# A change to a kernel

A Trainium2 kernel in raw Bass. Each change is traced through the code before it is run; then its result is given, and at the end why.

## The inputs

The reference program's inputs, by name, type and shape:

~~~text
x: float32 [12500, 256]
src: int32 [200000]
dst: int32 [200000]
L0_gnn_W_pre: float32 [256, 256]
L0_gnn_b_pre: float32 [256]
L0_gnn_W1: float32 [256, 256]
L0_gnn_b1: float32 [256]
L0_gnn_W2: float32 [256, 256]
L0_gnn_b2: float32 [256]
L0_gnn_W_post: float32 [256, 256]
L0_gnn_b_post: float32 [256]
L1_gnn_weight: float32 [256, 256]
L1_gnn_attn_l: float32 [4, 64]
L1_gnn_attn_r: float32 [4, 64]
~~~

## The kernel

This version passes the check below. Parts that the changes do not touch are left out, as marked.

~~~python
import math
from collections import defaultdict
from contextlib import ExitStack
import numpy as np
import concourse.bass as bass
from concourse import mybir
from concourse.alu_op_type import AluOpType as ALU
ACT = mybir.ActivationFunctionType
AX = mybir.AxisListType
F32 = mybir.dt.float32
F16 = mybir.dt.float16
I32 = mybir.dt.int32
N = 12500
E = 200000
D = 256
H = 4
EPS = 1e-5
NT = 98
NPAD = NT * 128
NC = 1563
NBLK = 49
# ... lines 22 to 28 stand in the diff
GT = 26
NQ = 4
NGC = (ND + NQ - 1) // NQ
HT_ = NT // 2
W0 = 128
BC = 2
CG = 16
# ... lines 36 to 39 left out
GR = 8
# ... lines 41 to 43 left out
NG = 13
XG = 6
HG = 64
# ... lines 47 to 56 left out
NLO, NHI = windows()
# ... lines 58 to 60 left out
NCS = int(np.nonzero(NLO < 256 * max(DB1, DB2))[0].max()) + 1
G = (NCS + CG - 1) // CG
GP = (G + 3) // 4 * 4
def group_windows():
# ... lines 65 to 72 left out
    for g in range(G):
        q = (128 * CG * g + 0.5) / E
        sd = 5.0 * N * math.sqrt(q * (1 - q) / E)
        glo.append(max(0, math.floor(N * q - sd - 2)))
        ghi.append(min(N - 1, math.ceil(N * q + sd + 2)))
    return np.array(lo), np.array(hi) - np.array(lo) + 1, np.array(glo), np.array(ghi)
JLO, JW, GLO, GHI = group_windows()
# ... lines 80 to 90 stand in the diff
    win[2, :CG] = JW - 1
    win[3, :G], win[4, :G] = GLO, GHI
    bsel = np.zeros((128, 128), np.float32)
    bsel[np.arange(128) // CG * CG, np.arange(128)] = 1.0
    sel = np.zeros((16, 8, 128), np.float32)
# ... lines 96 to 117 left out
    def op(self, eng, fn, w=(), sig=None, k=1):
        self.q[eng].append((tuple(w), fn, sig, k))
        if sig is not None:
            assert self.owner.setdefault(sig, eng) == eng
            self.n[sig] += k
            return (sig, self.n[sig])
        return None
    def dma(self, eng, out, in_, w=(), sig=None):
        return self.op(eng, lambda e: e.dma_start(out, in_), w, sig, 16)
    def replay(self, name, e, sems):
        seen = defaultdict(int)
        for w, fn, sig, k in self.q[name]:
# ... lines 130 to 138 left out
def gnn_program(nc, x, src, dst, w_pre, b_pre, w1, b1, w2, b2, w_post, b_post, wgt, att_l, att_r,
                cst, win, sel, tri, gst, gbase, iok, bsel, out):
    ctx = ExitStack()
    early = ExitStack()
    pre = ExitStack()
    cv = ExitStack()
    sc1 = ExitStack()
    sc2 = ExitStack()
    ga_ = ExitStack()
    def sb(name, shape, dt, c=ctx):
        return c.enter_context(nc.sbuf_tensor(name, shape, dt))
    t1d = nc.dram_tensor("t1d", [NPAD, RW], F16, kind="Internal").ap()
# ... lines 151 to 157 stand in the diff
    op, dma = Q.op, Q.dma
    DI = sb("DI", [128, NG, 128], I32, early)
    SI = sb("SI", [128, NG, 128], I32, early)
# ... lines 161 to 166 stand in the diff
    TI2 = sb("TI2", [128, 512], I32, early)
    LOH = sb("LOH", [128, NC], F16, early)
    HIH = sb("HIH", [128, NC], F16, early)
    IO16 = sb("IO16", [128, 16, HG], F16, early)
    OL = [sb(f"OL{i}", [128, 16, HG], F16, early) for i in range(2)]
    OH = [sb(f"OH{i}", [128, HW, HG], F16, early) for i in range(2)]
# ... lines 173 to 178 left out
    SELT = sb("SELT", [16, 8, 128], F32, early)
    CNT = sb("CNT", [16, NPAD // 16], F32, early)
# ... lines 181 to 192 left out
    WLO = sb("WLO", [4, 2, D], F16, early)
    SF = sb("SF", [128, D], F32, early)
    SE = sb("SE", [128, D], I32, early)
    SINV = sb("SINV", [128, D], F32, early)
    SCOL = sb("SCOL", [128, 2], F32, early)
    ONES = sb("ONES", [128, 128], F32, early)
    ATT = sb("ATT", [128, 2, D], F32, early)
# ... lines 200 to 206 stand in the diff
    idh = sb("idh", [128, 128], F16)
    ioh = sb("ioh", [128, W0], F16)
    RELD = sb("RELD", [128, G * CG], F16)
    OFS = sb("OFS", [1, GP], I32)
    BAS = sb("BAS", [1, GP], F32)
    TOTE = sb("TOTE", [1, 1], F32)
    SRCI = sb("SRCI", [128, NCS], I32)
    DINV = sb("DINV", [128, NT], F32)
    DINV2 = sb("DINV2", [128, NT], F32)
    WC = sb("WC", [128, 2, D], F32)
# ... lines 217 to 219 left out
    WA = sb("WA", [128, 2, 8], F32)
    B3T = sb("B3T", [128, D], F32)
    B3 = B3T[0:3, :]
    B2H = sb("B2H", [4, D], F16)
# ... lines 224 to 229 stand in the diff
    IOK = sb("IOK", [128, 2, GN * HT_], F16)
    GVIO = sb("GVIO", [128, NGC], F32)
    ZR = sb("ZR", [1, 512], F16)
    EPST = sb("EPST", [128, 1], F32)
    XR = [sb(f"XR{i}", [128, 4, D], F32, pre) for i in range(XG)]
    ST = [sb(f"ST{i}", [128, 4, 6], F32, pre) for i in range(2)]
    MV = sb("MV", [128, NT, 2], F32, pre)
    GB_ = sb("GB_", [NQ * GT, NGC + 1], F32, pre)
    GSZ = sb("GSZ", [NQ * GT, NGC], F32, pre)
    GSI = sb("GSI", [NQ * GT, NGC], I32, pre)
# ... lines 240 to 244 left out
    SM = [sb(f"SM{i}", [128, NT], F32, pre) for i in range(8)]
    DHL = sb("DHL", [128, 2, NT], F16, pre)
# ... lines 247 to 249 left out
    PS = [ctx.enter_context(nc.psum_tensor(f"PS{i}", [128, 512], F32)) for i in range(8)]
    ld_cst = dma("sp", CST[:], cst, sig="ld_cst")
# ... lines 252 to 277 left out
    ld_src = load_edges(src, SI, [m_si], "ld_src")
# ... lines 279 to 310 left out
    trd = transposes(dcast, None)
# ... lines 312 to 324 left out
    for k in range(4):
        c0, n = 512 * k, ncols(k)
        ps = PS[k][:, 0:n]
# ... lines 328 to 347 left out
               sig="d_pre")
        op("dve", lambda e, c0=c0, n=n: e.tensor_copy(LOH[:, c0:c0 + n], TI[:, 0:n]), [l], sig="d_pre")
        hrel = op("dve", lambda e, c0=c0, n=n: e.tensor_tensor(HIH[:, c0:c0 + n], TI2[:, 0:n], CW[:, c0:c0 + n],
                                                               op=ALU.subtract), [h, ld_win], sig="d_pre")
# ... lines 352 to 358 stand in the diff
                t = op("pe", lambda e, jb=jb, ib=ib: e.transpose(
                    PS[4][:, 256 * jb + 128 * ib:256 * jb + 128 * ib + 128], WP[:, ib, 128 * jb:128 * jb + 128], idf),
                    [ld_w] + sum(rel_tok.values(), []), sig="p_pre")
        t = op("pe", lambda e: e.transpose(PS[5][:, 0:2], BPK[:], idf[0:2, 0:2]), sig="p_pre")
        return t
    wt = wtr()
    wpt = op("act", lambda e: e.copy(WPT[:].rearrange("p k f -> p (k f)"), PS[4][:, :]), [wt], sig="a_pre")
# ... lines 366 to 383 left out
    for k in range(4):
        c0, n = 512 * k, min(ncols(k), NCS - 512 * k)
        if n > 0:
            srci = op("act", lambda e, k=k, c0=c0, n=n: e.copy(SRCI[:, c0:c0 + n], PS[k][:, 0:n]), [strd[k]], sig="a_pre")
# ... lines 388 to 427 left out
    hist_tok = []
    def hist_step(i):
        c0 = HG * i
# ... lines 431 to 439 left out
        for c in range(c0, c0 + n):
            kp = 128 if c < NC - 1 else 64
            h0 = int(HI0[c])
            parts = []
# ... lines 444 to 466 left out
    w_done = None
    for i in range(NH):
        hist_step(i)
        stats_step(i)
        if i == 3:
            w_done = scales()
# ... lines 473 to 479 left out
    for s in range(8):
        degp = op("pe", lambda e, s=s: e.matmul(PS[4][:, 0:NT], SELT[:, s, :], CNT[:, s::8], start=(s == 0), stop=(s == 7)),
                  [cnt, ld_w, ("d_pre", Q.n["d_pre"])], sig="p_pre")
    deg, var, ra, rb, ta, tb = SM[0], SM[1], SM[2], SM[3], SM[4], SM[5]
# ... lines 484 to 504 left out
    gsi = op("dve", lambda e: e.tensor_scalar(GSI[:], PS[5][0:NQ * GT, 256:256 + NGC], float(E - 128), None, op0=ALU.min),
             sig="d_pre")
    flat = lambda a: a.rearrange("(e k) -> e k", k=1)
    for c in range(NGC):
        for t_, a_ in ((GS, src), (GD, dst)):
            ld_grp = op("pool", lambda e, t_=t_, a_=a_, c=c: e.indirect_dma_start(
                out=t_[:, c, :], out_offset=None, in_=flat(a_),
                in_offset=bass.IndirectOffsetOnAxis(ap=GSI[:, c:c + 1], axis=0)), [gsi], sig="ld_grp", k=16)
    def rsq(root, val, tok, t):
        a = op("dve", lambda e: e.reciprocal(root[:], root[:]), [tok], sig="d_pre")
        a = op("dve", lambda e: e.tensor_tensor(t[:], root[:], root[:], op=ALU.mult), [a], sig="d_pre")
        a = op("dve", lambda e: e.tensor_tensor(t[:], t[:], val[:], op=ALU.mult), [a], sig="d_pre")
# ... lines 517 to 523 stand in the diff
    di = rsq(ra, deg, sd, ta)
    aa = op("dve", lambda e: e.scalar_tensor_tensor(AA[:], rb[:], 2048.0, ra[:], op0=ALU.mult, op1=ALU.mult), [di, rs],
            sig="d_pre")
    ab = op("dve", lambda e: e.scalar_tensor_tensor(BB[:], MV[:, :, 0], -1.0, AA[:], op0=ALU.mult, op1=ALU.mult), [aa],
            sig="d_pre")
    c1 = op("dve", lambda e: e.tensor_copy(DHL[:, 0, :], ra[:]), sig="d_pre")
    c2 = op("dve", lambda e: e.tensor_tensor(DHL[:, 1, :], ra[:], DHL[:, 0, :], op=ALU.subtract), [c1], sig="d_pre")
# ... lines 531 to 535 left out
    for g in range(25):
# ... lines 537 to 539 left out
        for j in range(nt):
            i = 4 * g + j
            hi, lo = T[:, i, 0:256], T[:, i, LOF:LOF + 256]
            kind = "DDAC"[j]
# ... lines 544 to 614 left out
    ld_b = ("ld_b", Q.n["ld_b"])
    pre_end = [gvio, keyt, t1done, st_sd, ld_b, w_done, srci, dv2, ("p_pre", Q.n["p_pre"]), ("a_pre", Q.n["a_pre"])]
    pre.close()
    GB = [sb(f"GB{i}", [128, BC, RW], F16, cv) for i in range(GR)]
    OW = [sb(f"OW{i}", [128, OB, WO], F16, cv) for i in range(OR)]
    ACC = sb("ACC", [128, 2, RN + WN], F32, cv)
    ASD = sb("ASD", [128, 2, 256], F32, cv)
    ADJ = [sb(f"ADJ{i}", [128, HT_, 128], F16, cv) for i in range(2)]
    OHL = sb("OHL", [128, GT, 128], F16, cv)
    OHK = [sb(f"OHK{i}", [128, 2, GN * HT_], F16, cv) for i in range(OKR)]
# ... lines 625 to 631 stand in the diff
        for eng in engines:
            Q.q[eng].append((tuple(toks), None, None, 0))
    join(pre_end)
    op("pool", lambda e: e.memset(DS[:, 257:258], 0.0), sig="ms_d")
    dsz = ("ms_d", 1)
    AG = [PS[i][:, 0:2 * WN].rearrange("p (h n) -> p h n", h=2) for i in range(2)]
    CP = [PS[i][0:2, 2 * WN:3 * WN] for i in range(2)]
    DB = PS[3]
    BLD = [PS[4], PS[5]]
    PX = PS[7]
# ... lines 642 to 648 stand in the diff
                try:
                    next(todo[0])
                    return
# ... lines 652 to 654 left out
        cols = [(0, 0), (1, 128), (0, lof), (1, lof + 128)]
        ncs = int(np.nonzero(NLO < 256 * dblk)[0].max()) + 1
        nb = (ncs + BC - 1) // BC
        ng = (ncs + CG - 1) // CG
        gw = [int((JLO + JW)[min(CG, ncs - CG * g) - 1]) for g in range(ng)]
# ... lines 660 to 666 stand in the diff
        def onehots(u):
            n = min(OB, ncs - OB * u)
            j = OB * u % CG
            w = int(JW[j:j + n].max())
            war = [pe_tok[min(OB * (u - OR) + OB, ncs) // BC - 1]] if u >= OR else []
            oh_tok[u] = op("dve", lambda e: e.tensor_tensor(
                OW[u % OR][:, 0:n, 0:w], ioh[:, 0:w].unsqueeze(1).to_broadcast([128, n, w]),
                RELD[:, OB * u:OB * u + n].unsqueeze(2).to_broadcast([128, n, w]), op=ALU.is_equal), war, sig="d_oh")
        def begin(B):
# ... lines 676 to 681 left out
            for j in range(2):
                t = 2 * B + j
                for i, (hf, c0) in enumerate(cols):
                    m = op("pe", lambda e, j=j, t=t, i=i, hf=hf, c0=c0: e.matmul(
                        PX[:, 256 * hf + 128 * j:256 * hf + 128 * j + 128], tv[:, t, c0:c0 + 128], idh[:],
                        start=(j == 0 and i == 0), stop=(j == 1 and i == 3)), hold["x"] + tready(t),
                        sig="p_in" if j == 1 and i == 3 else None)
            e1 = op("act", lambda e: e.copy(ACC[:, :, 256 * k:256 * k + 256], PX[:].rearrange("p (h n) -> p h n", h=2)),
                    [m] + hold[("as", k)], sig="a_in")
            hold["x"] = [e1]
            init[B] = [e1]
# ... lines 693 to 699 stand in the diff
                        OFS[0:1, g:g + 4], engines=[mybir.EngineType.DVE], min_val=0, max_val=RN - 1)[1]
                op("dve", load)
            w = gw[g]
            bank = AG[g % 2]
            cb = CP[g % 2]
            def agg(e):
                o = ACC[:, :, bass.ds(regs["v"][g % 4], w)]
                return e.tensor_tensor(o, o, bank[:, :, 0:w], op=ALU.add)
            def dsum(e):
                o = CACC[0:2, bass.ds(regs["v"][g % 4], w)]
                return e.tensor_tensor(o, o, cb[:, 0:w], op=ALU.add)
# ... lines 711 to 716 stand in the diff
                    for tl in [ACC[:]] + ([CACC[0:2, :].unsqueeze(1)] if ly == 1 else []):
                        a = op("dve", lambda e, tl=tl: e.tensor_tensor(tl[:, :, 0:WN], tl[:, :, 0:WN], tl[:, :, RN:RN + WN],
                                                                       op=ALU.add), [a], sig="d_ad")
                        a = op("dve", lambda e, tl=tl: e.memset(tl[:, :, RN:RN + WN], 0.0), [a], sig="d_ad")
            for B in range(dblk):
                if last[B] == g:
                    k = B % SL
                    c = slice(256 * k, 256 * k + 256)
                    todo.append(epilogue(B, ("as", k), ACC[:, :, c], CACC[:, c] if ly == 1 else None, a))
        def sparse(b):
            cs = list(range(BC * b, min(ncs, BC * b + BC)))
            w = ([pe_tok[b - GR]] if b >= GR else []) + (start if b == 0 else [])
            for c in cs:
                rdy = op("pool", lambda e, c=c: e.indirect_dma_start(
                    out=GB[b % GR][:, c - BC * b, 0:rw], out_offset=None, in_=table,
                    in_offset=bass.IndirectOffsetOnAxis(ap=SRCI[:, c:c + 1], axis=0)), w, sig=f"ld_g{b % GR}", k=16)
            for c in cs:
# ... lines 734 to 740 stand in the diff
                        for B in blocks[u] if u < ng else ():
                            if B not in init:
# ... lines 743 to 748 stand in the diff
                if ly == 1:
                    mms.insert(1, (CP[g % 2][:, n0:n0 + wd], gb[:, 256:LOF + 257:LOF]))
                for i, (o, l) in enumerate(mms):
                    z = i == len(mms) - 1
# ... lines 753 to 759 stand in the diff
        bp_tok, ba_tok, cv_tok, ohd = {}, {}, {}, {}
        dense_ev = {}
        def dense_onehots(n):
            p, i = steps[n]
            t, h = parts[p]
# ... lines 765 to 790 left out
        def products(p, i):
# ... lines 792 to 797 left out
            for m in range(m0, m1):
                s = HT_ * h + m
                for c0 in (0, lof):
                    fin = h == 1 and m == HT_ - 1 and c0 == lof
# ... lines 802 to 869 left out
        hold["bld"] = [ba_tok[S - 1], ba_tok[S - 2]]
        hold["open"] = [("d_ad", Q.n["d_ad"])]
    WID = sb("WID", [128, CG], F32, sc1)
    BLH = CSD[0:1, 0:2 * G].rearrange("p (k g) -> p k g", g=G)
# ... lines 874 to 880 stand in the diff
    ld_wid = dma("sp", WID[:], win[2, 0:CG].partition_broadcast(128), sig="ld_wid")
    op("dve", lambda e: e.memset(VIO[:], 0.0), sig="d_v")
    vio = [ld_wid, ("d_v", 1)]
    for k, (g0, g1) in enumerate((u, min(G, u + DW)) for u in range(0, G, DW)):
# ... lines 885 to 890 left out
        op("dve", lambda e, k=k, d=d: e.tensor_reduce(VIO[:, k:k + 1], d, axis=AX.XY, op=ALU.max), [v], sig="d_v")
        v = op("dve", lambda e, r=r, d=d: e.tensor_scalar(d, r, -1.0, None, op0=ALU.mult), [("d_v", Q.n["d_v"])], sig="d_v")
        vio = [op("dve", lambda e, k=k, d=d: e.tensor_reduce(VIO[:, 4 + k:5 + k], d, axis=AX.XY, op=ALU.max), [v], sig="d_v")]
    for k in range(2):
        a_, b_ = (BLH[:, 0, :], BAS[:, 0:G]) if k == 0 else (BAS[:, 0:G], BLH[:, 1, :])
        v = op("dve", lambda e, a_=a_, b_=b_: e.tensor_tensor(DEV1,
# ... lines 897 to 906 stand in the diff
    hold["asd"] = [("d_v", Q.n["d_v"])]
    flag_tok = op("dve", lambda e: e.tensor_scalar(FLAG[:], VRW[:, 128:129], 0.0, None, op0=ALU.is_gt), [v], sig="d_v")
    tok1 = {}
# ... lines 910 to 916 stand in the diff
        yield
        for j in range(2):
            z = PS[6][:, 256 * j:256 * j + 256]
            op("pe", lambda e, j=j, z=z: e.matmul(z, cs_[:, 128 * j:128 * j + 128], B3, start=True, stop=False),
               [ev, ld_sd] + hold["z"])
# ... lines 922 to 924 left out
        hold[key] = [m]
        done.add(B)
        yield
# ... lines 928 to 934 stand in the diff
            h = op("dve", lambda e, j=j: e.tensor_copy(ts[:, j, 0:256], t3[j][:]), [v] + hold[("t2s", zk)], sig="d_z")
# ... lines 936 to 942 stand in the diff
    st_t2 = [(f"st_t2{i}", Q.n[f"st_t2{i}"]) for i in range(2)]
    sc1.close()
# ... lines 945 to 951 stand in the diff
    H2 = WC
    XCS = B3T
    join(st_t2 + [("d_ad", Q.n["d_ad"]), ("d_v", Q.n["d_v"])])
    TV2 = T[:].rearrange("p t r -> p (t r)")[:, 0:NT * RW2].rearrange("p (t r) -> p t r", r=RW2)
    tld = {}
    for g in range(14):
        nt = 7
        tld[g] = dma("sp", TV2[:, 7 * g:7 * g + nt, :],
                     t2d[896 * g:896 * g + 128 * nt, :].rearrange("(j p) r -> p j r", p=128), sig=f"ld_t{g}")
    hold2 = defaultdict(list)
    tok2 = {}
# ... lines 963 to 969 stand in the diff
            ld_x = dma("sp", xt[:], x[256 * B:256 * B + 256, :].rearrange("(j p) d -> p j d", p=128), hold2[("xt", k)],
                       sig=f"ld_y{k}")
        else:
            z = op("dve", lambda e: e.memset(xt[:, 1, :], 0.0), hold2[("xt", k)], sig="d_e2")
            dma("sp", xt[:, 0, :], x[256 * B:256 * B + 128, :], hold2[("xt", k)], sig=f"ld_y{k}")
            ld_x = dma("sp", xt[0:84, 1, :], x[256 * B + 128:N, :], [z], sig=f"ld_y{k}")
# ... lines 976 to 983 left out
        hold[key] = [m]
# ... lines 985 to 990 left out
        for j in range(2):
# ... lines 992 to 994 left out
            for fb in range(2):
                m = op("pe", lambda e, j=j, y=y, fb=fb: e.matmul(y, z2[:, fb, 128 * j:128 * j + 128], WPO[:, fb, :],
                                                                 start=False, stop=(fb == 1)), [zr], sig="p_e2")
        hold2["z2"] = [m]
        hold2[("s4", k)] = [m]
        yield
        for j in range(2):
# ... lines 1002 to 1008 stand in the diff
        for j in range(2):
            v = op("dve", lambda e, j=j: e.bn_stats(ST2[k][:, j, :], x1s[:, j, :]), [v], sig="d_e2")
        for j in range(2):
            u = op("dve", lambda e, j=j: e.bn_aggr(MV2[k][:, j, :], ST2[k][:, j, :]), [v] + hold2[("rs", k)], sig="d_e2")
        u = op("dve", lambda e: e.tensor_scalar(va, MV2[k][:, :, 1], EPS, None, op0=ALU.add), [u], sig="d_e2")
        yield
# ... lines 1015 to 1019 left out
        u = op("dve", lambda e: e.tensor_scalar(t1, t1, -0.5, 1.5, op0=ALU.mult, op1=ALU.add), [u], sig="d_e2")
        u = op("dve", lambda e: e.tensor_tensor(ro, ro, t1, op=ALU.mult), [u], sig="d_e2")
        u = op("dve", lambda e: e.scalar_tensor_tensor(nm, MV2[k][:, :, 0], -1.0, ro, op0=ALU.mult, op1=ALU.mult), [u],
               sig="d_e2")
        yield
        for j in range(2):
# ... lines 1026 to 1032 stand in the diff
                m = op("pe", lambda e, j=j, hf=hf: e.transpose(PX[:, 256 * hf + 128 * j:256 * hf + 128 * j + 128],
                                                               h2[:, j, 128 * hf:128 * hf + 128], idf), [v] + hold["x"],
                       sig="p_e2")
        hold2["h2"] = [m]
        busy.add("x")
        yield
# ... lines 1039 to 1042 left out
        for j in range(2):
            for hf in range(2):
                m = op("pe", lambda e, j=j, hf=hf: e.matmul(PS[2][:, 8 * j:8 * j + 8], ht[:, hf, j, :], WA[:, hf, :],
                                                            start=(hf == 0), stop=(hf == 1)), [v] + hold["y"], sig="p_e2")
        hold2["htw"] = [m]
        hold["y"] = [m]
        yield
        al = AL[:, 2 * B:2 * B + 2, :] if B < 4 else ALS[k][:]
        v = op("act", lambda e: e.copy(al.rearrange("p t k -> p (t k)"), PS[2][:, 0:16]), [m] + hold2[("al", k)], sig="a_e2")
# ... lines 1052 to 1060 stand in the diff
                v = op("act", lambda e, j=j: e.copy(XCS[:], PS[2][:, 256:512]), [m] + hold2["xc"], sig="a_e2")
# ... lines 1062 to 1166 stand in the diff
    deg_d = nc.dram_tensor("deg_d", [N, 1], F32, kind="Internal").ap()
    tab_d = nc.dram_tensor("tab_d", [N, D], F32, kind="Internal").ap()
    agg_d = nc.dram_tensor("agg_d", [N, D], F32, kind="Internal").ap()
    x1_d = nc.dram_tensor("x1_d", [N, D], F32, kind="Internal").ap()
    xt_d = nc.dram_tensor("xt_d", [N, D + 8], F32, kind="Internal").ap()
# ... lines 1172 to 1315 left out
    section(N // SE_, [
# ... lines 1317 to 1319 left out
        ("pool", lambda e, i: e.indirect_dma_start(out=g_ra[:], out_offset=None, in_=xt_d,
                                                   in_offset=bass.IndirectOffsetOnAxis(ap=g_sc[:, 0:1], axis=0))),
        ("pool", lambda e, i: e.indirect_dma_start(out=g_rb[:], out_offset=None, in_=xt_d,
                                                   in_offset=bass.IndirectOffsetOnAxis(ap=g_dc[:, 0:1], axis=0))),
# ... lines 1324 to 1337 left out
    for k, (count, steps) in enumerate(sections):
        group = k if count > N // SE_ else "t"
        sig, per, at, ndma = [], defaultdict(int), [], defaultdict(int)
        for eng, _ in steps:
# ... lines 1342 to 1352 left out
    def section_done(e, sems, k):
        sig, per, at, base = plan[k]
        s = sig[-1][0]
        e.wait_ge(sems[s], base.get(s, 0) + sections[k][0] * per[s])
    def general(eng, e, sems):
        for k, (count, steps) in enumerate(sections):
            sig, per, at, base = plan[k]
# ... lines 1360 to 1362 left out
            def body(i):
                for u, (en, fn) in enumerate(steps):
                    if en != eng:
                        continue
                    if u > 0:
                        s = sig[u - 1][0]
                        e.wait_ge(sems[s], i * per[s] + (base.get(s, 0) + at[u - 1]))
                        e.sem_inc(sems[f"s{group}_go_{eng}"], 1)
                    fn(e, i).then_inc(sems[sig[u][0]], sig[u][1])
                if steps[0][0] == eng:
                    s = sig[-1][0]
                    e.wait_ge(sems[s], i * per[s] + (base.get(s, 0) + per[s]))
# ... lines 1375 to 1386 left out
    def run_engine(name, e):
        Q.replay(name, e, sems)
        e.wait_ge(sems[st_o[0]], st_o[1])
# ... lines 1390 to 1393 left out
    def _(e):
        run_engine("sp", e)
    @block.scalar
    def _(e):
        run_engine("act", e)
    @block.gpsimd
    def _(e):
        run_engine("pool", e)
    @block.vector
    def _(e):
        run_engine("dve", e)
    @block.tensor
    def _(e):
# ... lines 1407 to 1411 left out
def kernel(**inputs):
# ... lines 1413 to 1422 left out
    for name, a in arrays.items():
        args.append(nc.dram_tensor(name, a.shape, _mybir.dt.from_np(a.dtype), kind="ExternalInput").ap())
    args.append(nc.dram_tensor("out_0", (N, D), _mybir.dt.float32, kind="ExternalOutput").ap())
# ... lines 1426 to 1428 left out
~~~

## The check

Each version is built for the chip and then run in the instruction-level simulator with its race detector on. The run must end, and the outputs must be finite and agree with the reference within bounds. A version can fail by a data race, a semaphore race, a deadlock, NaN or inf, wrong values, a read of memory that it has not written, or a refusal by the build. The simulator fills memory that was never written with NaN and refuses most reads of bytes that still belong to an earlier tile.

## Change 1, to the kernel above

~~~diff
--- before.py
+++ after.py
@@ -22,7 +22,7 @@
 RW = 516
 LOF = 258
 RW2 = 512
-DB1, DB2 = 35, 36
+DB1, DB2 = 34, 36
 DT0 = 2 * min(DB1, DB2)
 ND = NT - DT0
 GN = 5
@@ -80,11 +80,25 @@
 WN = int((JLO + JW).max())
 WO = int(JW.max())
 assert 3 * WN <= 512 and WO <= W0 and JLO[0] == 0
+T0 = NLO[:NT] >> 5
+KC = (NHI[:NT] >> 5) - T0 + 1
+NX = int((T0 + KC).max())
+NXT = (NX + 3) // 4
+assert KC.max() <= 4 and NXT <= 8
+C32, CNH, CT0, CWD = 128 + W0 + 1, 128 + W0 + 9, 128 + W0 + 13, 128 + W0 + 15
+AU = 4
+AG_ = [12] * 7 + [8, 4, 2]
+assert sum(AG_) == NT
 def constants():
-    cst = np.zeros((128, 128 + W0 + 1), np.float32)
+    cst = np.zeros((128, CWD), np.float32)
     cst[:, 0:128] = np.eye(128)
     cst[:, 128:128 + W0] = np.arange(W0)
     cst[:, 128 + W0] = np.arange(128)
+    p = np.arange(128)[:, None]
+    cst[:, C32:C32 + 8] = p + 32 * (np.arange(8) - 3)[None, :]
+    cst[:, CNH:CNH + 4] = (p >> 2) + 32 * np.arange(4)[None, :]
+    cst[0:NT, CT0] = 32 * T0
+    cst[0:NT, CT0 + 1] = 32 * KC - 1
     win = np.zeros((6, max(NC, G)), np.float32)
     win[0, :NC] = HI0
     win[1, :CG] = JLO
@@ -151,7 +165,8 @@
     t2d = nc.dram_tensor("t2d", [NPAD, RW2], F16, kind="Internal").ap()
     sdf = nc.dram_tensor("sdf", [3, NPAD], F32, kind="Internal").ap()
     sdh = nc.dram_tensor("sdh", [4, NPAD], F16, kind="Internal").ap()
-    xcd = nc.dram_tensor("xcd", [7 * 128, D], F32, kind="Internal").ap()
+    xcd = nc.dram_tensor("xcd", [NXT * 128, D], F32, kind="Internal").ap()
+    drd = nc.dram_tensor("drd", [NT, 128], F16, kind="Internal").ap()
     x1d = nc.dram_tensor("x1d", [NPAD, D], F32, kind="Internal").ap()
     ald = nc.dram_tensor("ald", [NPAD, 4], F32, kind="Internal").ap()
     Q = Queues()
@@ -161,6 +176,8 @@
     DF = sb("DF", [128, NG, 128], F32, early)
     CW = sb("CW", [128, NC], F32, early)
     BSEL = sb("BSEL", [128, 128], F32, early)
+    R0 = sb("R0", [NT, 128], F32, early)
+    RH0 = sb("RH0", [NT, 128], F16, early)
     JLR = sb("JLR", [1, CG], F32, early)
     DTI = sb("DTI", [128, 512], I32, early)
     TI = sb("TI", [128, 512], I32, early)
@@ -200,7 +217,7 @@
     WM = sb("WM", [128, 2, 2, D], F32, early)
     early.close()
     T = sb("T", [128, NT, RW], F16)
-    CST = sb("CST", [128, 128 + W0 + 1], F32)
+    CST = sb("CST", [128, CWD], F32)
     idf = CST[:, 0:128]
     iof = CST[:, 128:128 + W0]
     pidx = CST[:, 128 + W0:129 + W0]
@@ -224,6 +241,8 @@
     BPH = sb("BPH", [4, D], F16)
     FLAG = sb("FLAG", [1, 1], I32)
     AL = sb("AL", [128, 8, 8], F32)
+    ARS = sb("ARS", [128, NT, 4], F32)
+    DVI = sb("DVI", [NT, 2], F32)
     ALS = [sb(f"ALS{i}", [128, 2, 8], F32) for i in range(2)]
     KEYT = sb("KEYT", [128, NGC * NQ * GT], F32)
     LOT = sb("LOT", [128, NGC * NQ * GT], F16)
@@ -352,7 +371,16 @@
         if k == 0:
             hrel0 = hrel
     hrels = hrel
-    scast = op("act", lambda e: e.copy(DF[:], SI[:]), [ld_src, trd[3]], sig="a_pre")
+    t = op("dve", lambda e: e.tensor_scalar(R0[:], DF[0:NT, 0, :], CST[0:NT, CT0:CT0 + 1], None, op0=ALU.subtract), [ld_cst],
+           sig="d_pre")
+    rh = op("dve", lambda e: e.tensor_copy(RH0[:], R0[:]), [t], sig="d_pre")
+    op("dve", lambda e: e.tensor_reduce(DVI[:, 0:1], R0[:], axis=AX.X, op=ALU.max), sig="d_pre")
+    t = op("dve", lambda e: e.tensor_reduce(DVI[:, 1:2], R0[:], axis=AX.X, op=ALU.min), sig="d_pre")
+    op("dve", lambda e: e.tensor_scalar(DVI[:, 0:1], DVI[:, 0:1], CST[0:NT, CT0 + 1:CT0 + 2], None, op0=ALU.subtract), [t],
+       sig="d_pre")
+    rdf = op("dve", lambda e: e.tensor_scalar(DVI[:, 1:2], DVI[:, 1:2], -1.0, None, op0=ALU.mult), sig="d_pre")
+    st_dr = dma("sp", drd, RH0[:], [rh], sig="st_dr")
+    scast = op("act", lambda e: e.copy(DF[:], SI[:]), [ld_src, trd[3], rdf], sig="a_pre")
     def wtr():
         for jb in range(2):
             for ib in range(2):
@@ -517,7 +545,7 @@
         a = op("dve", lambda e: e.tensor_scalar(t[:], t[:], -0.5, 1.5, op0=ALU.mult, op1=ALU.add), [a], sig="d_pre")
         return op("dve", lambda e: e.tensor_tensor(root[:], root[:], t[:], op=ALU.mult), [a], sig="d_pre")
     iok_ = op("dve", lambda e: e.tensor_copy(IOK[:], IOF[:]), sig="d_pre")
-    early_end = [gsi, iok_, hist_tok[-1], degp, w_done, srci, ("ld_b", Q.n["ld_b"])]
+    early_end = [gsi, iok_, hist_tok[-1], degp, w_done, srci, ("ld_b", Q.n["ld_b"]), st_dr]
     op("pool", lambda e: e.memset(T[:, :, 257:258], 0.0), early_end, sig="ms_t")
     m_t = op("pool", lambda e: e.memset(T[:, :, 515:516], 0.0), sig="ms_t")
     rs = rsq(rb, var, sv, tb)
@@ -625,7 +653,7 @@
     DS = sb("DS", [128, 258], F32, cv)
     CACC = sb("CACC", [3, RN + WN], F32, sc1)
     CSD = sb("CSD", [3, 256], F32, sc1)
-    T3 = [sb(f"T3{i}", [128, D], F32, sc1) for i in range(4)]
+    T3 = [sb(f"T3{i}", [128, D], F32, sc1) for i in range(2)]
     T2S = [sb(f"T2S{i}", [128, 2, RW2], F16, sc1) for i in range(2)]
     engines = ("sp", "act", "pool", "dve", "pe")
     def join(toks):
@@ -642,7 +670,7 @@
     hold = defaultdict(list)
     done, busy = set(), set()
     epn = [0]
-    def conv(ly, dblk, table, start, tv, lof, tready, epilogue):
+    def conv(ly, dblk, table, start, tv, lof, tready, epilogue, extra=None):
         todo, later = [], []
         def stage():
             while todo:
@@ -660,7 +688,7 @@
         blocks = [range(int(GLO[g]) >> 8, (int(GHI[g]) + gw[g] - 1 >> 8) + 1) for g in range(ng)]
         last = {B: max(g for g in range(ng) if B in blocks[g]) for B in range(dblk)}
         rw = RW if ly == 1 else RW2
-        regs = {}
+        regs, more = {}, {}
         op("dve", lambda e: e.memset(ACC[:, :, RN:RN + WN], 0.0), [("d_ad", Q.n["d_ad"])], sig="d_ad")
         if ly == 1:
             op("dve", lambda e: e.memset(CACC[0:2, RN:RN + WN], 0.0), sig="d_ad")
@@ -693,7 +721,7 @@
             if ly == 1:
                 init[B].append(dma("sp", CACC[0:3, 256 * k:256 * k + 256], sdf[:, 256 * B:256 * B + 256], hold[("as", k)],
                                    sig=f"ld_c{k}"))
-        def add(g, t):
+        def add(g, t, more):
             if g % 4 == 0:
                 def load(e):
                     regs["v"] = nc.values_load_multi_w_load_instructions(
@@ -711,6 +739,8 @@
             a = op("dve", agg, [t, ("d_ad", Q.n["d_ad"])] + sum((init[B] for B in blocks[g]), []), sig="d_ad")
             if ly == 1:
                 a = op("dve", dsum, sig="d_ad")
+            if more:
+                a = more[1](t)
             add_tok[g] = a
             for r in range(RN, 256 * dblk, RN):
                 if GLO[g] < r and (g == ng - 1 or GLO[g + 1] >= r):
@@ -734,7 +764,8 @@
                 g, j = c // CG, c % CG
                 fin = j == CG - 1 or c == ncs - 1
                 if j == 0:
-                    ca = (3 if ly == 1 else 2) * WN
+                    ca = 3 * WN
+                    more[g] = extra(g) if extra else None
                     op("pe", lambda e, g=g, ca=ca: e.matmul(PS[g % 2][:, 0:ca], ZR[:, 0:128], ZR[:, 0:ca], start=True, stop=False),
                        [add_tok[g - 2]] if g >= 2 else hold["open"])
                     for u in (g, g + 1):
@@ -743,6 +774,8 @@
                                 begin(B)
                 gb = GB[b % GR][:, c - BC * b, :]
                 wd, n0 = int(JW[j]), int(JLO[j])
+                if fin and more[g]:
+                    more[g][0]()
                 ow = OW[c // OB % OR][:, c % OB, 0:wd]
                 wt = [rdy, oh_tok[c // OB]]
                 mms = [(AG[g % 2][:, hf, n0:n0 + wd], gb[:, c0:c0 + 128]) for hf, c0 in cols]
@@ -753,7 +786,7 @@
                     t = op("pe", lambda e, o=o, l=l, ow=ow, sp=(fin and z): e.matmul(o, l, ow, start=False, stop=sp),
                            wt if i == 0 else [], sig="p_cv" if z and (fin or c == cs[-1]) else None)
                 if fin:
-                    later.append(lambda g=g, t=t: add(g, t))
+                    later.append(lambda g=g, t=t, m=more[g]: add(g, t, m))
             pe_tok[b] = t
         parts = [(t, h) for t in range(2 * dblk, NT) for h in range(2)]
         steps = [(p, i) for p in range(len(parts)) for i in range(GT // 2)]
@@ -874,7 +907,7 @@
     DEV = ASD[:].rearrange("p h n -> p (h n)").rearrange("p (g j) -> p g j", j=CG)
     DW = 512 // CG
     DEV1 = ASD[0:1, 0, 0:G]
-    VIO = sb("VIO", [128, 10], F32, sc1)
+    VIO = sb("VIO", [128, 11], F32, sc1)
     VRW = sb("VRW", [1, 132], F32, sc1)
     for k in range(2):
         dma("sp", BLH[:, k, :], win[3 + k:4 + k, 0:G], sig="ld_wid")
@@ -897,10 +930,12 @@
                                                               a_, b_, op=ALU.subtract), vio, sig="d_v")
         vio = [op("dve", lambda e, k=k: e.tensor_reduce(VRW[:, 129 + k:130 + k], DEV1, axis=AX.X, op=ALU.max), [v], sig="d_v")]
     op("dve", lambda e: e.tensor_copy(VRW[:, 131:132], TOTE[:]), sig="d_v")
+    op("dve", lambda e: e.tensor_copy(VIO[0:NT, 7:8], DVI[:, 0:1]), [("d_v", 1)], sig="d_v")
+    op("dve", lambda e: e.tensor_copy(VIO[0:NT, 9:10], DVI[:, 1:2]), [("d_v", 1)], sig="d_v")
     op("dve", lambda e: e.tensor_reduce(VIO[:, 8:9], GVIO[:], axis=AX.X, op=ALU.max), sig="d_v")
     vio = [("d_v", Q.n["d_v"])]
-    v = op("dve", lambda e: e.tensor_reduce(VIO[:, 9:10], VIO[:, 0:9], axis=AX.X, op=ALU.max), vio, sig="d_v")
-    v = op("pe", lambda e: e.transpose(PS[2][0:1, 0:128], VIO[:, 9:10], idf), [v], sig="p_pre")
+    v = op("dve", lambda e: e.tensor_reduce(VIO[:, 10:11], VIO[:, 0:10], axis=AX.X, op=ALU.max), vio, sig="d_v")
+    v = op("pe", lambda e: e.transpose(PS[2][0:1, 0:128], VIO[:, 10:11], idf), [v], sig="p_pre")
     mv = op("dve", lambda e: e.memset(VRW[:, 128:129], 0.0), sig="d_v")
     v = op("dve", lambda e: e.tensor_copy(VRW[:, 0:128], PS[2][0:1, 0:128]), [v], sig="d_v")
     v = op("dve", lambda e: e.tensor_reduce(VRW[:, 128:129], VRW[:, 0:132], axis=AX.X, op=ALU.max), [v, mv], sig="d_v")
@@ -910,7 +945,7 @@
     def epilogue1(B, key, a, cs_, ev):
         n = epn[0]
         epn[0] += 1
-        ts, t3, zk = T2S[n % 2], T3[2 * (n % 2):2 * (n % 2) + 2], n % 2
+        ts, t3, zk = T2S[n % 2], T3, n % 2
         ld_sd = ev
         if key == "asd":
             ld_sd = dma("sp", cs_[2:3, :], sdf[2:3, 256 * B:256 * B + 256], hold[key], sig="ld_cd")
@@ -928,7 +963,7 @@
         for j in range(2):
             t = 2 * B + j
             v = op("act", lambda e, t=t, j=j: e.activation(t3[j][:], PS[6][:, 256 * j:256 * j + 256], ACT.Relu,
-                                                           scale=DINV2[:, t:t + 1]), [m] + hold[("t3", zk)], sig="a_z")
+                                                           scale=DINV2[:, t:t + 1]), [m] + hold["t3"], sig="a_z")
         hold["z"] = [v]
         yield
         for j in range(2):
@@ -936,7 +971,7 @@
         for j in range(2):
             v = op("dve", lambda e, j=j: e.tensor_tensor(ts[:, j, 256:512], t3[j][:], ts[:, j, 0:256], op=ALU.subtract), [h],
                    sig="d_z")
-        hold[("t3", zk)] = [v]
+        hold["t3"] = [v]
         hold[("t2s", zk)] = [dma("sp", t2d[256 * B:256 * B + 256, :].rearrange("(j p) r -> p j r", p=128), ts[:], [v],
                                  sig=f"st_t2{zk}")]
     conv(1, DB1, t1d, [], T[:], LOF, lambda t: [], epilogue1)
@@ -945,7 +980,7 @@
     ZR2 = sb("ZR2", [128, 2, 256], F32, sc2)
     SD4 = [sb(f"SD4{i}", [4, 256], F16, sc2) for i in range(2)]
     XT = [sb(f"XT{i}", [128, 2, D], F32, sc2) for i in range(2)]
-    X1S = [sb(f"X1S{i}", [128, 2, D], F32, sc2) for i in range(2)]
+    X1S = sb("X1S", [128, 2, D], F32, sc2)
     ST2 = [sb(f"ST2{i}", [128, 2, 6], F32, sc2) for i in range(2)]
     MV2 = [sb(f"MV2{i}", [128, 2, 2], F32, sc2) for i in range(2)]
     RS = [sb(f"RS{i}", [128, 4, 2], F32, sc2) for i in range(2)]
@@ -963,7 +998,7 @@
     def epilogue2(B, key, a, cs_, e1):
         k = epn[0] % 2
         epn[0] += 1
-        z2, xt, s4, h2, ht, x1s = ZR2, XT[k], SD4[k], H2, ZR2[:].rearrange("p h (j n) -> p h j n", j=2), X1S[k]
+        z2, xt, s4, h2, ht, x1s = ZR2, XT[k], SD4[k], H2, ZR2[:].rearrange("p h (j n) -> p h j n", j=2), X1S
         va, ro, t1, nm = (RS[k][:, i, :] for i in range(4))
         ld_s = dma("sp", s4[:], sdh[:, 256 * B:256 * B + 256], hold2[("s4", k)], sig=f"ld_s{k}")
         if B < NBLK - 1:
@@ -1002,7 +1037,7 @@
             t = 2 * B + j
             v = op("dve", lambda e, j=j, t=t: e.scalar_tensor_tensor(
                 x1s[:, j, :], PS[2][:, 256 * j:256 * j + 256], DINV[:, t:t + 1], xt[:, j, :], op0=ALU.mult, op1=ALU.add),
-                [m, ld_x] + hold2[("x1", k)], sig="d_e2")
+                [m, ld_x] + hold2["x1"], sig="d_e2")
         hold["y"] = [v]
         hold2[("xt", k)] = [v]
         st_x1 = dma("sp", x1d[256 * B:256 * B + 256, :].rearrange("(j p) d -> p j d", p=128), x1s[:], [v], sig=f"st_x1{k}")
@@ -1026,7 +1061,7 @@
             v = op("act", lambda e, j=j: e.activation(h2[:, j, :], x1s[:, j, :], ACT.Relu, bias=nm[:, j:j + 1],
                                                       scale=ro[:, j:j + 1]), [u] + hold2["h2"], sig="a_e2")
         hold2[("rs", k)] = [v]
-        hold2[("x1", k)] = [v, st_x1]
+        hold2["x1"] = [v, st_x1]
         yield
         for j in range(2):
             for hf in range(2):
@@ -1052,9 +1087,11 @@
         hold2[("al", k)] = [dma("sp", ald[256 * B:256 * B + 256, :].rearrange("(j p) k -> p j k", p=128), al[:, :, 0:4], [v],
                                 sig=f"st_al{k}")]
         hold["y"] = [v]
+        if 2 * B < NXT:
+            aldone[B] = v
         for j in range(2):
             t = 2 * B + j
-            if t < 7:
+            if t < NXT:
                 for hf in range(2):
                     m = op("pe", lambda e, j=j, hf=hf: e.matmul(PS[2][:, 256:512], ht[:, hf, j, :], WGT[:, hf, :],
                                                                 start=(hf == 0), stop=(hf == 1)), [v], sig="p_e2")
@@ -1062,105 +1099,148 @@
                 hold2["xc"] = [dma("sp", xcd[128 * t:128 * t + 128, :], XCS[:], [v], sig="st_xc")]
                 hold2["htw"] = [m]
                 hold["y"] = [v]
+    ROW = [sb(f"ROW{i}", [128, 2, 128], F16, sc2) for i in range(2)]
+    OTR = sb("OTR", [128, 4, 128], F32, sc2)
+    aldone = {}
+    xq = {"c": 0, "pe": [], "row": {}}
+    def extra(g):
+        c0, nbk = xq["c"], (NXT + 1) // 2
+        if c0 >= NT or len(aldone) < nbk:
+            return None
+        n = c0 // 2
+        xq["c"] += 2
+        rw = ROW[n % 2]
+        ld = dma("sp", rw[:].rearrange("p c e -> p (c e)"), drd[c0:c0 + 2, :].rearrange("c e -> (c e)").partition_broadcast(128),
+                 xq["row"].get(n - 2, []), sig=f"ld_r{n % 2}")
+        sl = []
+        for i in range(2):
+            t0, k = int(T0[c0 + i]), int(KC[c0 + i])
+            for t in range(t0 // 4, (t0 + k - 1) // 4 + 1):
+                sl.append((i, t, C32 + 3 + 4 * t - t0))
+        for u, (i, t, q) in enumerate(sl):
+            v = op("dve", lambda e, u=u, i=i, q=q: e.tensor_scalar(OTR[:, u, :], rw[:, i, :], CST[:, q:q + 1], None,
+                                                                   op0=ALU.is_equal), [ld] + xq["pe"], sig="d_xr")
+        xq["row"][n] = [v]
+        o = PS[g % 2][:, 2 * WN:2 * WN + 8]
+        def mm():
+            for u, (i, t, q) in enumerate(sl):
+                m = op("pe", lambda e, u=u, i=i, t=t: e.matmul(o[:, 4 * i:4 * i + 4], OTR[:, u, :], AL[:, t, 4:8], start=False,
+                                                               stop=False), [v] + list(aldone.values()), sig="p_xr")
+            xq["pe"] = [m]
+        return mm, lambda t: op("dve", lambda e: e.tensor_copy(ARS[:, c0:c0 + 2, :].rearrange("p c h -> p (c h)"), o), [t],
+                                sig="d_ad")
     hold["y"] = hold["open"]
     done.clear()
-    conv(2, DB2, t2d, [], TV2, 256, lambda t: [tld[t // 7]], epilogue2)
+    conv(2, DB2, t2d, [], TV2, 256, lambda t: [tld[t // 7]], epilogue2, extra)
+    assert xq["c"] == NT
     al_done = [("st_al0", Q.n["st_al0"]), ("st_al1", Q.n["st_al1"])]
     cv_end = al_done + [("p_cv", Q.n["p_cv"]), ("p_e2", Q.n["p_e2"]), ("a_e2", Q.n["a_e2"]), ("d_e2", Q.n["d_e2"]),
-              ("d_oh", Q.n["d_oh"])] + [(s, Q.n[s]) for s in ("st_x10", "st_x11", "st_xc")]
+              ("d_oh", Q.n["d_oh"]), ("d_ad", Q.n["d_ad"])] + [(s, Q.n[s]) for s in ("st_x10", "st_x11", "st_xc")]
     sc2.close()
     cv.close()
     join(cv_end)
-    GG = 14
-    XC = sb("XC", [128, 7, D], F32, ga_)
+    XCH = sb("XCH", [128, 4 * NXT, 64], F32, ga_)
     X1T = T[:].rearrange("p t r -> p (t r)").bitcast(F32)[:, 0:NT * D].rearrange("p (t r) -> p t r", r=D)
-    ld_xc = dma("sp", XC[:], xcd.rearrange("(t p) d -> p t d", p=128), sig="ld_xc")
-    x1l = [dma("sp", X1T[:, 14 * g:14 * g + 14, :], x1d[1792 * g:1792 * g + 1792, :].rearrange("(j p) d -> p j d", p=128),
-               sig=f"ld_t{g}") for g in range(7)]
-    AGT = [sb(f"AGT{i}", [128, GG, 4], F32, ga_) for i in range(2)]
-    SC = [sb(f"SC{i}", [128, GG, 4], F32, ga_) for i in range(2)]
-    SM1 = [sb(f"SM1{i}", [128, GG], F32, ga_) for i in range(2)]
-    DRW = [sb(f"DRW{i}", [128, GG, 128], I32, ga_) for i in range(2)]
-    PCT = sb("PCT", [128, 7], F32, ga_)
-    NOT = 24
-    OT = [[sb(f"OT{k}_{i}", [128, 128], F32, ga_) for i in range(NOT)] for k in range(2)]
-    TM = [sb(f"TM{i}", [128, 64], F32, ga_) for i in range(2)]
-    pairs = [list(range(int(NLO[c]) >> 7, (int(NHI[c]) >> 7) + 1)) for c in range(NT)]
-    assert max(max(p) for p in pairs) < 7
-    for t in range(7):
-        pc = op("dve", lambda e, t=t: e.tensor_scalar(PCT[:, t:t + 1], pidx, 128.0 * t, None, op0=ALU.add), sig="d_g")
+    AGT = sb("AGT", [128, NT, 4], F32, ga_)
+    SC = sb("SC", [128, NT, 4], F32, ga_)
+    SM1 = sb("SMX", [128, NT], F32, ga_)
+    SR = [sb(f"SR{i}", [128, max(AG_), 128], F32, ga_) for i in range(2)]
+    DRW = [sb(f"DRW{i}", [128, 14, 128], F16, ga_) for i in range(7)]
+    WO_ = [sb(f"WO{i}", [128, 4, AU, 128], F32, ga_) for i in range(2)]
+    ld_dr = [dma("sp", DRW[g][:].rearrange("p c e -> p (c e)"), drd[14 * g:14 * g + 14, :].rearrange("c e -> (c e)")
+                 .partition_broadcast(128), sig="ld_t7")for g in range(1)]
+    ld_xc = dma("sp", XCH[:], xcd.rearrange("n (h d) -> (n h) d", h=H).rearrange("(t q) d -> q t d", q=128), sig="ld_xc")
+    x1l = []
+    for g in range(7):
+        x1l.append(dma("sp", X1T[:, 14 * g:14 * g + 14, :],
+                       x1d[1792 * g:1792 * g + 1792, :].rearrange("(j p) d -> p j d", p=128), sig=f"ld_t{g}"))
+        if g < 6:
+            ld_dr.append(dma("sp", DRW[g + 1][:].rearrange("p c e -> p (c e)"), drd[14 * g + 14:14 * g + 28, :].rearrange(
+                "c e -> (c e)").partition_broadcast(128), sig=f"ld_t{8 + g}"))
+    ga = {}
+    for g, n in enumerate(AG_):
+        for c in range(sum(AG_[:g]), sum(AG_[:g + 1])):
+            ga[g] = op("pool", lambda e, c=c: e.indirect_dma_start(
+                out=AGT[:, c, :], out_offset=None, in_=ald, in_offset=bass.IndirectOffsetOnAxis(ap=SRCI[:, c:c + 1], axis=0)),
+                sig=f"ld_g{g % GR}", k=16)
     gw = defaultdict(list)
-    loads = {}
-    for g in range(NT // GG):
-        k = g % 2
-        loads[g] = dma("sp", DRW[k][:].rearrange("p c e -> p (c e)"), dst[GG * 128 * g:GG * 128 * (g + 1)]
-                       .partition_broadcast(128), gw[("drw", k)], sig=f"ld_dr{k}")
-        for i in range(GG):
-            c = GG * g + i
-            ga = op("pool", lambda e, c=c, i=i, k=k: e.indirect_dma_start(
-                out=AGT[k][:, i, :], out_offset=None, in_=ald,
-                in_offset=bass.IndirectOffsetOnAxis(ap=SRCI[:, c:c + 1], axis=0)), gw[("agt", k)], sig=f"ld_a{k}", k=16)
-        n = 0
-        ps = PS[k]
-        oh, slot = {}, {}
-        for i in range(GG):
-            c = GG * g + i
-            for t in pairs[c]:
-                o = OT[k][n]
-                slot[(i, t)] = o
-                oh[i] = op("dve", lambda e, o=o, i=i, t=t, k=k: e.tensor_scalar(
-                    o[:], DRW[k][:, i, :], PCT[:, t:t + 1], None, op0=ALU.is_equal), [loads[g], pc] + gw[("ot", k)], sig="d_g")
-                n += 1
-        assert n <= NOT
-        gw[("drw", k)] = [oh[GG - 1]]
-        for i in range(GG):
-            ts = pairs[GG * g + i]
-            for u, t in enumerate(ts):
-                m = op("pe", lambda e, o=slot[(i, t)], t=t, i=i, u=u, ts=ts, ps=ps: e.matmul(
-                    ps[:, 4 * i:4 * i + 4], o[:], AL[:, t, 4:8], start=(u == 0), stop=(u == len(ts) - 1)),
-                    [oh[i]] + gw[("ar", k)], sig="p_g2")
-        s, r, ag = SC[k], SM1[k], AGT[k]
-        fl = lambda a: a[:].rearrange("p c h -> p (c h)")
-        v = op("dve", lambda e, s=s, ag=ag, ps=ps: e.tensor_tensor(fl(s), ps[:, 0:4 * GG], fl(ag), op=ALU.add),
-               [m, ga] + gw[("sc", k)], sig="d_g")
-        gw[("ar", k)] = [v]
-        gw[("agt", k)] = [v]
-        v = op("dve", lambda e, s=s: e.scalar_tensor_tensor(fl(s), fl(s), 0.01, fl(s), op0=ALU.mult, op1=ALU.max), [v], sig="d_g")
-        v = op("dve", lambda e, s=s, r=r: e.tensor_reduce(r[:], s[:], axis=AX.X, op=ALU.max), [v], sig="d_g")
-        v = op("dve", lambda e, s=s, r=r: e.tensor_tensor(s[:], s[:], r[:].unsqueeze(2).to_broadcast([128, GG, 4]),
-                                                          op=ALU.subtract), [v], sig="d_g")
-        a = op("act", lambda e, s=s: e.activation(fl(s), fl(s), ACT.Exp), [v], sig="a_g")
-        v = op("dve", lambda e, s=s, r=r: e.tensor_reduce(r[:], s[:], axis=AX.X, op=ALU.add), [a], sig="d_g")
-        v = op("dve", lambda e, r=r: e.reciprocal(r[:], r[:]), [v], sig="d_g")
-        v = op("dve", lambda e, s=s, r=r: e.tensor_tensor(s[:], s[:], r[:].unsqueeze(2).to_broadcast([128, GG, 4]),
-                                                          op=ALU.mult), [v], sig="d_g")
-        soft = v
-        for i in range(GG):
-            c = GG * g + i
-            ts = pairs[c]
-            px = PS[2 + c % 6][:, 0:256]
-            for u, t in enumerate(ts):
-                m = op("pe", lambda e, o=slot[(i, t)], t=t, u=u, ts=ts, px=px: e.matmul(
-                    px, o[:], XC[:, t, :], start=(u == 0), stop=(u == len(ts) - 1)), [ld_xc] + gw[("px", c % 6)], sig="p_g2")
-            tm = TM[c % 2]
-            v = op("dve", lambda e, tm=tm, px=px, s=s, i=i: e.tensor_scalar(tm[:], px[:, 0:64], s[:, i, 0:1], None,
-                                                                            op0=ALU.mult), [m, soft], sig="d_g")
-            for h in range(1, H):
-                v = op("dve", lambda e, tm=tm, px=px, s=s, i=i, h=h: e.scalar_tensor_tensor(
-                    tm[:], px[:, 64 * h:64 * h + 64], s[:, i, h:h + 1], tm[:], op0=ALU.mult, op1=ALU.add), [v], sig="d_g")
-            gw[("px", c % 6)] = [v]
-            x1 = X1T[:, c, :].rearrange("p (h d) -> p h d", h=H)
-            v = op("dve", lambda e, tm=tm, x1=x1: e.tensor_tensor(x1, x1, tm[:].unsqueeze(1).to_broadcast([128, H, 64]),
-                                                                  op=ALU.add), [v, x1l[c // 14]], sig="d_g")
-            if i % 2 == 1:
-                o = X1T[:, c - 1:c + 1, :]
-                if c < NT - 1:
-                    dma("sp", out[128 * (c - 1):128 * (c + 1), :].rearrange("(j p) d -> p j d", p=128), o, [v], sig="st_o")
-                else:
-                    dma("sp", out[128 * (c - 1):128 * c, :], o[:, 0, :], [v], sig="st_o")
-                    dma("sp", out[128 * c:N, :], o[0:84, 1, :], [v], sig="st_o")
-        gw[("sc", k)] = [v]
-        gw[("ot", k)] = [m]
+    fl = lambda a: a.rearrange("p c h -> p (c h)")
+    def softmax(g):
+        c0, c1 = sum(AG_[:g]), sum(AG_[:g + 1])
+        n = c1 - c0
+        s, r = SC[:, c0:c1, :], SM1[:, c0:c1]
+        rb = r.unsqueeze(2).to_broadcast([128, n, 4])
+        v = op("dve", lambda e: e.tensor_tensor(s, ARS[:, c0:c1, :], AGT[:, c0:c1, :], op=ALU.add), [ga[g]], sig="d_g")
+        v = op("dve", lambda e: e.scalar_tensor_tensor(fl(s), fl(s), 0.01, fl(s), op0=ALU.mult, op1=ALU.max), [v], sig="d_g")
+        v = op("dve", lambda e: e.tensor_reduce(r, s, axis=AX.X, op=ALU.max), [v], sig="d_g")
+        v = op("dve", lambda e: e.tensor_tensor(s, s, rb, op=ALU.subtract), [v], sig="d_g")
+        a = op("act", lambda e: e.activation(fl(s), fl(s), ACT.Exp), [v], sig="a_g")
+        yield
+        v = op("dve", lambda e: e.tensor_reduce(r, s, axis=AX.X, op=ALU.add), [a], sig="d_g")
+        v = op("dve", lambda e: e.reciprocal(r, r), [v], sig="d_g")
+        v = op("dve", lambda e: e.tensor_tensor(s, s, rb, op=ALU.mult), [v], sig="d_g")
+        soft[g] = op("act", lambda e: e.copy(SR[g % 2][:, 0:n, :].rearrange("p c (n h) -> p c n h", h=H),
+                                             s.unsqueeze(2).to_broadcast([128, n, 32, 4])),
+                     [v, ("p_g2", Q.n["p_g2"])], sig="a_g")
+    soft = {}
+    units = [(g, c, min(c + AU, sum(AG_[:g + 1]))) for g in range(len(AG_)) for c in range(sum(AG_[:g]), sum(AG_[:g + 1]), AU)]
+    at, wt, pt = {}, {}, {}
+    def spread(u):
+        g, c0, c1 = units[u]
+        for c in range(c0, c1):
+            at[u] = op("pe", lambda e, c=c: e.matmul(PS[u % 2][:, 128 * (c - c0):128 * (c - c0) + 128],
+                                                     SR[g % 2][:, c - sum(AG_[:g]), :], idf, start=True,
+                                                     stop=True), [soft[g]] + wt.get(u - 2, []), sig="p_g2")
+    def choose(u):
+        g, c0, c1 = units[u]
+        for k in range(int(KC[c0:c1].max())):
+            cs = [c for c in range(c0, c1) if KC[c] > k]
+            for x0, x1 in ((cs[0], cs[-1] + 1),):
+                parts = [(a, min(x1, (a // 14 + 1) * 14)) for a in sorted({x0, *(z for z in range(x0, x1) if z % 14 == 0)})]
+                for a, b in parts:
+                    w = op("dve", lambda e, k=k, a=a, b=b: e.scalar_tensor_tensor(
+                        WO_[u % 2][:, k, a - c0:b - c0, :], DRW[a // 14][:, a % 14:a % 14 + b - a, :], CST[:, CNH + k:CNH + k + 1],
+                        PS[u % 2][:, 128 * (a - c0):128 * (b - c0)].rearrange("p (c e) -> p c e", e=128), op0=ALU.is_equal,
+                        op1=ALU.mult), [at[u], ld_dr[a // 14]] + pt.get(u - 2, []), sig="d_g")
+        wt[u] = [w]
+    def weigh(u):
+        g, c0, c1 = units[u]
+        for c in range(c0, c1):
+            for k in range(int(KC[c])):
+                m = op("pe", lambda e, c=c, k=k: e.matmul(PS[2 + u % 2][:, 64 * (c - c0):64 * (c - c0) + 64],
+                                                          WO_[u % 2][:, k, c - c0, :], XCH[:, T0[c] + k, :], start=(k == 0),
+                                                          stop=(k == KC[c] - 1)), wt[u] + [ld_xc] + gw[u - 2], sig="p_g2")
+        pt[u] = [m]
+    def finish_unit(u):
+        g, c0, c1 = units[u]
+        n = c1 - c0
+        o = X1T[:, c0:c1, :]
+        x1 = o.rearrange("p c (h d) -> p c h d", h=H)
+        v = op("dve", lambda e: e.tensor_tensor(
+            x1, x1, PS[2 + u % 2][:, 0:64 * n].rearrange("p (c d) -> p c d", d=64).unsqueeze(2).to_broadcast([128, n, H, 64]),
+            op=ALU.add), pt[u] + [x1l[c] for c in {c0 // 14, (c1 - 1) // 14}], sig="d_g")
+        gw[u] = [v]
+        if c1 < NT:
+            dma("sp", out[128 * c0:128 * c1, :].rearrange("(j p) d -> p j d", p=128), o, [v], sig="st_o")
+        else:
+            dma("sp", out[128 * c0:128 * (c1 - 1), :].rearrange("(j p) d -> p j d", p=128), o[:, 0:n - 1, :], [v], sig="st_o")
+            dma("sp", out[128 * (c1 - 1):N, :], o[0:84, n - 1, :], [v], sig="st_o")
+    for u, (g, c0, c1) in enumerate(units):
+        if g not in soft:
+            it = softmax(g)
+            next(it)
+            if u > 0:
+                finish_unit(u - 1)
+            for _ in it:
+                pass
+            spread(u)
+        elif u > 0:
+            finish_unit(u - 1)
+        choose(u)
+        if u + 1 < len(units) and units[u + 1][0] in soft:
+            spread(u + 1)
+        weigh(u)
+    finish_unit(len(units) - 1)
     st_o = ("st_o", Q.n["st_o"])
     ga_.close()
     SE_ = 125
~~~

### Trace

1. Hunks in order.
- Constants: `DB1` 35 to 34, so `DT0` 68, `ND` 30, `NGC` 8. New `T0`, `KC`, `NXT`, `AU`, `AG_`; wider `cst`.
- DRAM: `xcd` resized, `drd` added.
- Early: `R0`, `RH0`. Resident: wider `CST`, `ARS`, `DVI`.
- Preamble: six DVE ops on `d_pre`, the store `st_dr`, `scast` waits `rdf`, `early_end` gains `st_dr`.
- `T3` four to two buffers; `VIO` 10 to 11 columns; `X1S` two to one.
- `conv` gains `extra`; layer 2 opens `3 * WN` columns of PS[0]/PS[1]; `mm` and the copy into `ARS` are added.
- `epilogue2`: `aldone`, and `t < NXT`.
- The tail is rewritten: `XCH`, `AGT`, `SC`, `SR`, `DRW`, `WO_`, PS[0..3], semaphores `ld_g*`, `ld_t*`, `d_g`, `a_g`, `p_g2`, `st_o`.

2. Preamble ops. `R0` reads `DF`, waiting only on `ld_cst`. Is `DF` written by then? Earlier DVE instructions in the queue consume the transposes of `DF`, so the cast into `DF` has finished. `rh` waits on `t` (`R0`), and both reductions stand behind that wait. The in-place `DVI` ops stand behind the wait on the min reduction's count, which also covers the max. `scast` overwrites `DF` only after `rdf`, which follows the read. `RH0` is released through `st_dr` in `early_end`. This closes.

3. `NGC` goes from 7 to 8. With `ND` = 30, the last group holds two real tiles out of four slots. The lines that fill `gst` for the spare slots are left out. The printed clamp `float(E - 128)` bounds the gather. Nothing printed shows a fault. `KEYT` grows by 104 * 4 = 416 bytes. Totals cannot be formed, because `RN`, `OB`, `OR` and `OKR` are left out.

4. `T3` with two buffers. Could the next epilogue's ACT write overtake the last read? The write waits on `hold["t3"]`, set to the last subtraction, which follows the copies on DVE; `todo[0]` runs before the next generator. For `X1S`, `hold2["x1"] = [v, st_x1]` holds both the ACT reader and the store; `bn_stats` precedes `v` by its chain. Both close.

5. `VIO`: the result moves to column 10, and columns 7 and 9 take `DVI`. `NCS` is near 1170, so `G` is near 74 and `DW` is 32: k runs 0..2, using columns 0..2 and 4..6. Column 7 is free and column 3 stays zero from the memset. The copies wait for that memset with `("d_v", 1)`. Closed.

6. `extra(g)`. First trip c0 = 0, n = 0: `ROW[0]` gets chunks 0 and 1 from `drd`. Each chunk spans at most two 128-node tiles, since `KC.max() <= 4`; four slots in `OTR` suffice. The column offset 4t - t0 lies in -3..3, so C32+3+offset stays within the eight constants. `OTR` waits on `xq["pe"]`, the previous group's `mm`, which is emitted before the next `extra`. `ROW[n % 2]` waits for the readers of n - 2. Last trip c0 = 96, n = 48, slot 0.

7. The PSUM side. `o` is eight columns at 2 * WN, opened by the ZR matmul of width `ca = 3 * WN`, so `start=False` adds to zero. `mm` runs before the final stopping matmul. The copy waits on `t`, and `add_tok[g] = a` makes group g + 2's opening wait for it. Layer 1 passes no `extra`. The 49 trips must fit: about 74 groups, of which some 8 plus the epilogue lag pass before four blocks are in `aldone`. About 59 or more remain. `AL` is guarded by `aldone.values()`. Closed on the printed lines.

8. The tail's arithmetic. `spread` transposes `SR` by `idf`: out[q, e] = s[e, q % 4]. `choose` multiplies by (row == (q >> 2) + 32k). `XCH` row q is node q >> 2, head q & 3, of 32-node block t. `weigh` therefore sums over nodes and heads, as the removed code did. `T0[c] + k` is a NumPy integer index; the Trainium skill does not say how the builder treats it.

9. The tail's banks. `spread(u)` writes PS[u%2] after `wt[u - 2]`; `weigh(u)` writes PS[2 + u%2] after `gw[u - 2]`, set by `finish_unit(u - 2)` in iteration u - 1. `WO_[u % 2]` waits on `pt[u - 2]`. `SR[g % 2]` waits on all issued `p_g2`. Several closed groups share a bank, but each finishes before the next `start=True`; the Trainium skill's PSUM page says `first_mm` clears bits and not data. Unit 0, a middle unit and the last unit, (9, 96, 98), all follow this. Emission order is topological, so no deadlock appears.

10. The loads. `x1l` uses `ld_t0`..`ld_t6`; `ld_dr` uses `ld_t7`..`ld_t13`. Each has a semaphore to itself in this phase. `ld_xc` is alone.

11. The attention gathers. `for g, n in enumerate(AG_)` has ten groups, signed `sig=f"ld_g{g % GR}"` with `GR = 8`. Group 0 (12 gathers) and group 8 (4 gathers) both use `ld_g0`; groups 1 and 9 both use `ld_g1`. Is group 8 held until group 0's wait has passed? The Pool op carries no `w` argument at all. The removed code waited on `gw[("agt", k)]` before reusing `ld_a{k}`, and conv's gathers wait on `pe_tok[b - GR]`.

12. The values. Let B0 be `ld_g0` after conv. `softmax(0)` waits for `ga[0]` = B0 + 192. Pool issues groups 0 to 9 back to back, so group 8 can add 64 to the same semaphore before that wait has passed. Eleven gathers of group 0 plus one of group 8 also make B0 + 192. Could issue order save it? The Trainium skill's DMA page says DMAs on one queue do not complete in order and warns that two in flight on one semaphore can pass a wait early; it asks for one semaphore per in-flight slot. No line orders them. For `ld_g1`, group 9 adds 32 against `ga[1]` = B1 + 192, the same defect.

13. Consequence: `softmax(0)` may read an `AGT` row that has not landed. The root is the wait that different increments can meet, which a race detector meets before values matter.

14. Ranking. The shared `ld_g0` and `ld_g1` without a guarding wait come first and rest on printed lines. The left-out group tables, the space total and the NumPy index stay open. Should the simulator complete Pool DMAs strictly in order, the version could pass. Forecast: a semaphore race at `ga[0]`.

Verdict before the run: it fails with a semaphore race (chance of passing: 27 in 100).

### Result

The version failed with a semaphore race.

~~~text
SemaphoreRace: Pool (I-14308) increments semaphore 127:ld_g0 from 4736 to 4752 and is not ordered after DVE (I-25969)'s wait for it >= 4736, which can be met by Pool (I-14032) (incremented it to 4560), Pool (I-14035) (incremented it to 4576), Pool (I-14038) (incremented it to 4592), Pool (I-14041) (incremented it to 4608), Pool (I-14044) (incremented it to 4624), Pool (I-14047) (incremented it to 4640), Pool (I-14050) (incremented it to 4656), Pool (I-14053) (incremented it to 4672), Pool (I-14056) (incremented it to 4688), Pool (I-14059) (incremented it to 4704), Pool (I-14062) (incremented it to 4720), Pool (I-14065) (incremented it to 4736) and also by Pool (I-14035) (incremented it to 4576), Pool (I-14038) (incremented it to 4592), Pool (I-14041) (incremented it to 4608), Pool (I-14044) (incremented it to 4624), Pool (I-14047) (incremented it to 4640), Pool (I-14050) (incremented it 
~~~

## Trying a fix

Steps 11 and 12 found it: I-14032 to I-14065 are group 0's twelve Pool gathers, 4544 + 192 = 4736, and I-14308 belongs to group 8, `8 % GR` = 0. The printed message is cut. Groups 1 and 9 share `ld_g1`; one guard on `ga[g - GR]` mends both pairs.

~~~diff
--- before.py
+++ after.py
@@ -1163,5 +1163,5 @@
             ga[g] = op("pool", lambda e, c=c: e.indirect_dma_start(
                 out=AGT[:, c, :], out_offset=None, in_=ald, in_offset=bass.IndirectOffsetOnAxis(ap=SRCI[:, c:c + 1], axis=0)),
-                sig=f"ld_g{g % GR}", k=16)
+                [ga[g - GR]] if g >= GR else [], sig=f"ld_g{g % GR}", k=16)
     gw = defaultdict(list)
     fl = lambda a: a.rearrange("p c h -> p (c h)")
~~~

Pool now waits until all twelve earlier gathers on the slot have landed, so groups 8 and 9 increment only after the counts that `softmax(0)` and `softmax(1)` wait for. The guard depends only on gathers already issued, so it adds no cycle, semaphore or byte. A second fault in the rewritten tail or in its reuse of PSUM, hidden so far by the early stop, remains the main risk. Chance of passing: 77 in 100.

The patched version passed the check.

The run confirms that ordering groups 8 and 9 behind `ga[g - GR]` clears the race and that nothing behind it fails this check; the patched version was not run on a chip. It cures the fault. It gives up one overlap: Pool issues group 8 after group 0 has landed, and group 9 after group 1. Eight groups in `AG_` would avoid the wrap, but 98 tiles then need a group of at least 13, so larger `SR` buffers.

## Why change 1 failed

For a wait for at least a count, a further increment is safe when it is ordered after the wait, or after the increments that the wait counted. The race checker applies that rule, and the DMA page of the Trainium skill gives its ground: DMAs in flight on one semaphore can meet a wait early. Before the change, `gw[("agt", k)]` held each reuse of `ld_a{k}`. On a chip `softmax(0)` could add an `AGT` row not yet landed; by the DMA page nothing orders the two groups' increments across engines, though 80 gathers stand between the groups (not run).

The trace in hindsight. The forecast was right, by the real cause; steps 11 and 12 decided it.

Step 2's ordering of `DF`, step 3's spare slots and step 7's group estimate lean on left-out lines. The patched version passes, so the space total, the NumPy index and the left-out group tables do not fail this check. Step 14's doubt about in-order completion is settled too: the checker asks for an ordering that the code itself gives, and Pool's wait on the earlier group supplies it.

To carry over. When a loop of gathers is issued ahead without waits and signed by `g % GR`, compare the number of groups with the number of semaphores. Where a wait counts only the earlier group, any group that wraps must be ordered after that wait, or after all the increments that wait counts, or have its own semaphore.
